# A change to a kernel

A Trainium2 kernel in raw Bass. Each change is traced through the code before it is run; then its result is given, and at the end why.

## The inputs

From the reference program:

~~~python
kernel_name = 'mk_decoder_preln_d1_seqx_r4_5abea3'
~~~

The reference program's inputs, by name, type and shape:

~~~text
x: float32 [32, 128, 512]
ctx_2048: float32 [32, 128, 512]
L0_attn_Wq: float32 [512, 512]
L0_attn_bq: float32 [512]
L0_attn_Wk: float32 [512, 512]
L0_attn_bk: float32 [512]
L0_attn_Wv: float32 [512, 512]
L0_attn_bv: float32 [512]
L0_attn_Wo: float32 [512, 512]
L0_attn_bo: float32 [512]
L0_xattn_wq: float32 [512, 512]
L0_xattn_bq: float32 [512]
L0_xattn_wkv: float32 [1024, 512]
L0_xattn_bkv: float32 [1024]
L0_xattn_wp: float32 [512, 512]
L0_xattn_bp: float32 [512]
L0_ffn_router_w: float32 [64, 512]
L0_ffn_w_gate: float32 [64, 512, 192]
L0_ffn_w_up: float32 [64, 512, 192]
L0_ffn_w_down: float32 [64, 192, 512]
~~~

## The kernel

This version passes the check below. Parts that the changes do not touch are left out, as marked.

~~~python
from contextlib import ExitStack
import numpy as np
import concourse.bass as bass
from concourse import mybir
F32 = mybir.dt.float32
F32R = mybir.dt.float32r
BF16 = mybir.dt.bfloat16
U32 = mybir.dt.uint32
ALU = mybir.AluOpType
ACT = mybir.ActivationFunctionType
AX_X = mybir.AxisListType.X
P = 128
B = 32
D = 512
KT = D // P
H = 16
DH = D // H
NG = 4
GH = H // NG
VW = DH + 1
E = 64
# ... lines 22 to 27 left out
SLOTS = E * CAP
NOWHERE = 2 * SLOTS
SCALE = float(DH) ** -0.5
LN_EPS = 1e-5
ROUND = 1.5 * 2.0 ** 23
# ... lines 33 to 39 stand in the diff
def until(eng, semaphore, value):
    if not isinstance(value, int) or value > 0:
# ... lines 42 to 48 stand in the diff
    def sb(name, shape, dt=F32):
        return st.enter_context(nc.sbuf_tensor(name, shape, dt))
    def sem(name):
        return st.enter_context(nc.semaphore(name))
    with st:
        bank = st.enter_context(nc.psum_tensor("bank", [P, 8, 512], F32))
        def bank_bf16(b):
            return bank[:, b, :].bitcast(BF16)[:, 0:D]
        idf = sb("idf", [P, P])
        idb = sb("idb", [P, P], BF16)
        mask_add = sb("mask_add", [P, P], BF16)
        before = sb("before", [P, P], BF16)
# ... lines 61 to 68 left out
        xq_wT = sb("xq_wT", [P, KT, D], BF16)
        xp_wT = sb("xp_wT", [P, KT, D], BF16)
        xq_ws = sb("xq_ws", [P, KT])
        xp_ws = sb("xp_ws", [P, KT])
# ... lines 73 to 80 stand in the diff
        ctx_sb = sb("ctx_sb", [P, D])
        xn = sb("xn", [P, D])
        xT_hi = sb("xT_hi", [P, KT, P], F32R)
        xT_lo = sb("xT_lo", [P, KT, P], F32R)
        roped = sb("roped", [P, 2 * D])
        qT = sb("qT", [P, NG, P])
        kbd = sb("kbd", [P, NG, GH, P])
        v1 = sb("v1", [P, H, VW])
# ... lines 89 to 91 left out
        att = sb("att", [P, D])
# ... lines 93 to 95 left out
        cT_hi = sb("cT_hi", [P, KT, P], F32R)
        cT_lo = sb("cT_lo", [P, KT, P], F32R)
        xk_sb = sb("xk_sb", [P, D])
        xkbd = sb("xkbd", [P, NG, GH, P])
        xv1 = sb("xv1", [P, H, VW])
        xn2 = sb("xn2", [P, D])
# ... lines 102 to 113 stand in the diff
        chosen = sb("chosen", [P, E], BF16)
        chosen_before = sb("chosen_before", [P, E], BF16)
        slots = sb("slots", [P, TOPK], U32)
        SMALL_AT = [0]
# ... lines 118 to 122 left out
        x_amax, x_s, x_rs = cols(1), cols(1), cols(1)
        o_amax, o_s, o_rs = cols(1), cols(1), cols(1)
        sums = cols(H)
        xsums = cols(H)
# ... lines 127 to 130 left out
        s_const = sem("const_loaded")
        s_wload = [sem(f"weight_loaded_{k}") for k in range(2)]
        s_bload = sem("bias_loaded")
        d_wchain = sem("dve_setup_step")
        s_x_in, s_x_res, s_ctx = sem("x_in_loaded"), sem("x_res_loaded"), sem("ctx_loaded")
        s_x2_stored, s_scatter, s_filled = sem("x2_stored"), sem("rows_scattered"), sem("routed_filled")
        s_init, s_init2 = sem("pool_constants"), sem("fill_row_ready")
        s_wsplit, s_wprep, s_wT, s_wTr = sem("weights_split"), sem("weight_steps"), sem("weight_transposed"), sem("weight_transposes_read")
        p_xT, p_qk, p_v = sem("pe_xT"), sem("pe_qk"), sem("pe_v")
# ... lines 140 to 146 stand in the diff
        p_x3T, p_log, p_pos = sem("pe_x3T"), sem("pe_logits"), sem("pe_positions")
# ... lines 148 to 154 stand in the diff
        d_ln = {k: sem(f"dve_ln_{k}") for k in ln}
        d_xT, d_rope, d_qT = sem("dve_xT"), sem("dve_rope"), sem("dve_qT")
# ... lines 157 to 173 stand in the diff
            for name in ("q", "k", "v", "xk", "xv", "o"):
                W[name] = tuple(matrices.enter_context(nc.sbuf_tensor(f"w_{name}_{part}", [P, KT, D], F32R))
                                for part in ("hi", "lo"))
# ... lines 177 to 208 left out
        def _(sp):
            sp.dma_start(x_in[:, :], x[0]).then_inc(s_x_in, 16)
            for dst, src in ((idf, ident_f), (cos_sb, cos_t), (sin_sb, sin_t), (slot_base, slot0)):
                sp.dma_start(dst[:, :], src).then_inc(s_const, 16)
            for k, src in enumerate((causal, prior)):
                sp.dma_start(att[:, k * P:(k + 1) * P], src).then_inc(s_const, 16)
            sp.dma_start(xq_bs[:, :], xbq.rearrange("(g p) -> p g", p=P),
# ... lines 216 to 221 stand in the diff
                sp.dma_start(STAGE[n % 2][:, :, :], src.rearrange("(t p) n -> p t n", p=P)).then_inc(s_wload[n % 2], 16)
# ... lines 223 to 231 stand in the diff
                sp.dma_start(bias_f[:, 0:D], src.unsqueeze(0).to_broadcast([2, D])).then_inc(s_bload, 16)
            sp.wait_ge(s_init2, 2)
            empty = row[:, :]
            for c in range(4):
                sp.dma_start(routed.rearrange("(e p) c -> p e c", p=CAP)[:, c * 16:(c + 1) * 16, :],
                             empty.unsqueeze(1).to_broadcast([P, 16, ROW])).then_inc(s_filled, 16)
            sp.dma_start(out[B], row[:, 0:D]).then_inc(s_filled, 16)
# ... lines 239 to 248 stand in the diff
                    until(sp, d_x1, at["prev"])
                    sp.dma_start(x_res[:, :], x[at["i"]]).then_inc(s_x_res, 16)
                if with_cross:
                    until(sp, d_x2, at["x2"])
                    sp.dma_start(out[at["i_cross"]], x2[:, :]).then_inc(s_x2_stored, 16)
# ... lines 254 to 258 left out
            sp.wait_ge(p_y, B)
# ... lines 260 to 262 left out
            sp.wait_ge(s_x2_stored, 16 * B)
            sp.wait_ge(s_scatter, 16 * TOPK * B)
            def load_expert(n, e, k, first):
# ... lines 266 to 268 left out
                sp.dma_start(rows[k][:, :], routed_e[e][:, 0:D + 1]).then_inc(s_rows[k], 16)
                sp.dma_start(share[k][:, :], share_of(e), allow_slow_non_contiguous=True).then_inc(s_rows[k], 16)
# ... lines 271 to 277 left out
            sp.wait_ge(s_added, 16 * E)
        @block.tensor
        def _(pe):
            def turn(b, src, done):
                for t in range(KT):
                    last = pe.transpose(bank[:, b, t * P:(t + 1) * P], src[:, t * P:(t + 1) * P], idf[:, :])
                last.then_inc(done, 1)
            def turn_bf16(b, src, done):
# ... lines 286 to 297 stand in the diff
            def project_int8(b, src, w, done):
                for t in range(KT):
                    last = pe.matmul(bank[:, b, :], src[:, t, :], w[:, t, :], start=(t == 0), stop=(t == KT - 1))
                last.then_inc(done, 1)
            def scores(b, g, q, kb, causal_mask, done):
                last = pe.matmul(bank[:, b, :], q[:, g, :], kb[:, g, :, :].rearrange("p j t -> p (j t)"),
                                 start=True, stop=not causal_mask)
                if causal_mask:
                    last = pe.matmul(bank[:, b, :], idb[:, :], mask_add[:, :].unsqueeze(1).to_broadcast([P, GH, P]),
                                     start=False, stop=True)
                last.then_inc(done, 1)
            def turn_probs(b, g, done):
                for j in range(GH):
                    last = pe.transpose(bank[:, b, j * P:(j + 1) * P], probs[:, g, j * P:(j + 1) * P], idf[:, :])
                last.then_inc(done, 1)
            def weigh(b, g, vals, done):
                for j in range(GH):
                    h = g * GH + j
                    at = (h % 8) * VW
                    last = pe.matmul(bank[:, b, at:at + VW], probsT[:, g, j * P:(j + 1) * P], vals[:, h, :],
                                     start=True, stop=True)
                last.then_inc(done, 1)
# ... lines 320 to 325 left out
            def next_xT(ordinal):
                until(pe, d_ln["self"], nth(ordinal, 7, 7))
                until(pe, a_pT, nth(ordinal - 1, 4, 3))
                turn(0, xn, p_xT)
            def body(cur, with_self, with_cross, with_before, last_x):
                prev = cur - 1
                if with_self:
                    until(pe, a_xT, cur)
                    until(pe, d_xT, cur)
                    until(pe, a_xkbd, prev)
                    project(1, xT_hi, xT_lo, "q")
                    until(pe, d_att, nth(prev, 4, 4))
# ... lines 338 to 410 stand in the diff
                        turn_probs(SELF_BANK[g], g, p_pT)
                if with_cross:
                    until(pe, a_o8T, prev)
                    project_int8(7, xo8T, xp_wT, p_xp)
                if with_self:
                    for g in range(2, 4):
                        until(pe, a_exp, nth(cur, 4, g + 1))
                        turn_probs(SELF_BANK[g], g, p_pT)
# ... lines 419 to 441 stand in the diff
                    until(pe, d_aT, cur)
                    project(4, attT_hi, attT_lo, "o").then_inc(p_y, 1)
            pe.wait_ge(s_const, 16 * N_CONST)
            pe.wait_ge(s_init, 9)
            for n, (w8, bias_row) in enumerate(((0, None), (1, None))):
                pe.wait_ge(s_wprep, 6 + n + 1)
                src = roped[:, :].bitcast(BF16).rearrange("p (g n) -> p g n", g=KT) if n == 0 else \
                    rot[:, :].bitcast(BF16).rearrange("p (g n) -> p g n", g=KT)
                for t in range(KT):
                    for g in range(KT):
                        last = pe.transpose(bank_bf16(t)[:, g * P:(g + 1) * P], src[:, g, t * P:(t + 1) * P], idb[:, :])
                last.then_inc(s_wT, 1)
                pe.wait_ge(s_wTr, n + 1)
            pe.wait_ge(s_wprep, 9)
            for g in range(KT):
# ... lines 457 to 463 stand in the diff
            body(1, True, False, False, False)
            body(2, True, True, False, False)
            with pe.Fori(3, B) as cur:
# ... lines 467 to 515 left out
        def _(act):
            def copy(dst, src, done):
                act.activation(dst, src, ACT.Copy).then_inc(done, 1)
# ... lines 519 to 523 left out
            def exponentials(b, g, done):
# ... lines 525 to 528 left out
                last.then_inc(done, 1)
            def flat(t):
                return t[:, :, :].rearrange("p t n -> p (t n)")
            def next_xT(ordinal):
                until(act, p_xT, ordinal)
                until(act, p_v, ordinal - 1)
                copy(flat(xT_hi), bank[:, 0, :], a_xT)
            def cross_exp(g, prev):
                until(act, d_xmax, nth(prev, 4, g + 1))
                until(act, p_pT, nth(prev, 4, 4))
# ... lines 539 to 578 stand in the diff
                        until(act, p_xpT, nth(prev, 4, g + 1))
                        until(act, p_pv, nth(prev, 4, 4))
                        copy(probsT[:, g, :], bank[:, CROSS_BANK[g], :], a_xpT)
                if with_self:
                    for g in range(NG):
                        if with_cross:
                            until(act, p_xpT, nth(prev, 4, g + 1))
                        until(act, d_max, nth(cur, 4, g + 1))
# ... lines 587 to 597 stand in the diff
                        if with_cross:
                            until(act, p_xpv, nth(prev, 4, 4))
                        copy(probsT[:, g, :], bank[:, SELF_BANK[g], :], a_pT)
                    if not last_x:
# ... lines 602 to 609 stand in the diff
                    copy(flat(attT_hi), bank[:, 6, :], a_aT)
                    until(act, p_xkT, cur)
                    until(act, p_xs, nth(prev, 4, 4))
                    spread_keys(1, xkbd, (0, 1))
                if with_cross:
# ... lines 615 to 617 left out
                if with_self:
                    spread_keys(1, xkbd, (2, 3)).then_inc(a_xkbd, 1)
# ... lines 620 to 653 left out
        def _(dve):
            def norm_start(kind, src, m):
                s, c = d_ln[kind], ln[kind]
                dve.bn_stats(c["stats"], src).then_inc(s, 1)
# ... lines 658 to 661 left out
                dve.tensor_scalar(c["v"], c["mv"][:, 1:2], LN_EPS, None, ALU.add).then_inc(s, 1)
            def norm_end(kind, src, dst, m):
                s, c = d_ln[kind], ln[kind]
                until(dve, g_pow[kind], m)
                dve.scalar_tensor_tensor(out=c["t"], in0=c["v"], scalar=c["r0"], in1=c["r0"], op0=ALU.mult,
                                         op1=ALU.mult).then_inc(s, 1)
                until(dve, s, nth(m, 7, 4))
                dve.tensor_scalar(c["u"], c["t"], -0.5, 1.5, ALU.mult, ALU.add).then_inc(s, 1)
                until(dve, s, nth(m, 7, 5))
# ... lines 671 to 689 stand in the diff
                                  hi[:, :, :].rearrange("p t n -> p (t n)").bitcast(F32), ALU.subtract).then_inc(done, 1)
            def group_max(b, g, ready, value, done):
# ... lines 692 to 707 stand in the diff
                dve.scalar_tensor_tensor(out=ok, in0=bank[:, 7, E:2 * E], scalar=float(CAP), in1=m01,
                                         op0=ALU.is_lt, op1=ALU.mult).then_inc(d_r2, 1)
                dve.scalar_tensor_tensor(out=at, in0=bank[:, 7, E:2 * E], scalar=-1.0, in1=slot_base[:, :],
                                         op0=ALU.mult, op1=ALU.add).then_inc(d_r2, 1)
            def route_slots(m):
                s = d_r2
                ok, at, key = (router[:, k, :] for k in (3, 4, 5))
                until(dve, s, nth(m, 6, 2))
                dve.tensor_tensor(key, ok, at, ALU.mult).then_inc(s, 1)
# ... lines 717 to 721 left out
                dve.tensor_scalar(slots[:, :], key8, -1.0, float(NOWHERE), ALU.mult, ALU.add).then_inc(s, 1)
                dve.tensor_tensor(chosen_before[:, :], chosen_before[:, :], chosen[:, :], ALU.add).then_inc(s, 1)
            def next_xT(ordinal):
                until(dve, a_xT, ordinal)
                until(dve, p_v, ordinal - 1)
                low_part(xT_lo, 0, xT_hi, d_xT)
            def rotate(cur):
# ... lines 729 to 736 left out
                dve.tensor_tensor(ro, qk, cos_sb[:, :].unsqueeze(1).to_broadcast([P, heads, DH]),
                                  ALU.mult).then_inc(d_rope, 1)
                dve.tensor_tensor(rt[:, :, 0:hd], qk[:, :, hd:DH],
                                  sin_sb[:, 0:hd].unsqueeze(1).to_broadcast([P, heads, hd]),
                                  ALU.mult).then_inc(d_rope, 1)
                dve.tensor_tensor(rt[:, :, hd:DH], qk[:, :, 0:hd],
                                  sin_sb[:, hd:DH].unsqueeze(1).to_broadcast([P, heads, hd]),
                                  ALU.mult).then_inc(d_rope, 1)
                until(dve, d_rope, nth(cur, 4, 3))
                dve.tensor_tensor(roped[:, :], roped[:, :], rot[:, :], ALU.add).then_inc(d_rope, 1)
            def body(cur, with_self, with_cross, with_before, last_x):
                prev = cur - 1
                if with_cross:
                    until(dve, p_y, prev)
                    until(dve, s_x_res, prev * 16)
                    dve.tensor_tensor(x1[:, :], bank[:, 4, :], x_res[:, :], ALU.add).then_inc(d_x1, 1)
                    until(dve, d_x1, prev)
                    norm_start("cross", x1[:, :], prev)
# ... lines 755 to 766 stand in the diff
                    rotate(cur)
                    if not last_x:
                        until(dve, s_x_in, (cur + 1) * 16)
                        norm_start("self", x_in[:, :], cur + 1)
                if with_before:
                    route_slots(prev - 1)
                if with_self and not last_x:
# ... lines 774 to 804 stand in the diff
                    dve.scalar_tensor_tensor(out=x2[:, :], in0=bank[:, 7, :], scalar=o_s, in1=xp_row[:, :],
                                             op0=ALU.mult, op1=ALU.mult).then_inc(d_x2, 1)
                    until(dve, d_x2, nth(prev, 2, 1))
                    until(dve, g_x1b, prev)
                    dve.tensor_tensor(x2[:, :], x2[:, :], x1[:, :], ALU.add).then_inc(d_x2, 1)
# ... lines 810 to 825 stand in the diff
                if with_cross:
                    route_max(prev)
                    route_choose_rest(prev)
            def self_max(g, cur, with_cross):
                if with_cross:
                    until(dve, a_xexp, nth(cur - 1, 4, g + 1))
                group_max(SELF_BANK[g], g, p_s, nth(cur, 4, g + 1), d_max)
            def route_max(m):
                until(dve, p_log, m)
                dve.tensor_reduce(l_max, bank[:, 7, 0:E], AX_X, ALU.max, negate=True).then_inc(d_r1, 1)
            def route_choose_rest(m):
# ... lines 837 to 841 left out
                dve.reciprocal(e_rs, e_sum).then_inc(s, 1)
# ... lines 843 to 847 left out
                dve.tensor_scalar(t_den, t_sum, e_rs, 1e-20, ALU.mult, ALU.add).then_inc(s, 1)
# ... lines 849 to 851 left out
                dve.reciprocal(t_rd, t_den).then_inc(s, 1)
                dve.tensor_copy(chosen[:, :], m01).then_inc(s, 1)
                until(dve, s, nth(m, 11, 9))
                dve.tensor_tensor(t_f, e_rs, t_rd, ALU.mult).then_inc(s, 1)
                until(dve, s, nth(m, 11, 10))
                dve.scalar_tensor_tensor(out=row[:, D + 1:ROW], in0=ex, scalar=t_f, in1=m01, op0=ALU.mult,
                                         op1=ALU.mult).then_inc(s, 1)
# ... lines 859 to 863 left out
            def chained(instruction):
                step[0] += 1
                instruction.then_inc(d_wchain, 1)
                dve.wait_ge(d_wchain, step[0])
            for n, (name, _) in enumerate(weights_in):
                dve.wait_ge(s_wload[n % 2], 16 * (n // 2 + 1))
                hi, lo = W[name]
# ... lines 871 to 880 stand in the diff
                dve.wait_ge(s_bload, 16 * (n + 1))
                chained(dve.tensor_copy(hi_b, bias_f[:, 0:D]))
                chained(dve.tensor_tensor(lo_b, bias_f[:, 0:D], x1[0:2, :], ALU.subtract))
                chained(dve.tensor_scalar(lo_b, lo_b, pick[:, 1:2], None, ALU.mult))
                dve.scalar_tensor_tensor(out=bias2[name][:, :], in0=x1[0:2, :], scalar=pick[:, 0:1], in1=lo_b,
                                         op0=ALU.mult, op1=ALU.add).then_inc(s_wprep, 1)
                dve.wait_ge(s_wprep, n + 1)
            for n, (src, dst, ws) in enumerate(((STAGE[2], roped, xq_ws), (STAGE[3], rot, xp_ws))):
# ... lines 889 to 897 left out
                dve.tensor_scalar(whole, src[:, :, :], ROUND, None, ALU.subtract).then_inc(s_wprep, 1)
# ... lines 899 to 904 left out
            dve.memset(kbd[:, :, :, :], 0.0).then_inc(d_wchain, 1)
            dve.memset(xkbd[:, :, :, :], 0.0).then_inc(d_wchain, 1)
# ... lines 907 to 920 left out
            def multiply(n, k):
                until(dve, m_silu, n)
                until(dve, m_hT, n - 2)
                dve.tensor_tensor(hidden[k % 2], bank[:, 2 + k % 2, F:2 * F], gated[k % 2],
                                  ALU.mult).then_inc(m_h, 1)
            def scale_output(n, k, use):
# ... lines 927 to 930 left out
                dve.tensor_scalar(scaled_y[k % 2][:, :], bank[:, 6 + k % 2, :], share[k], None,
                                  ALU.mult).then_inc(m_y, 1)
# ... lines 933 to 953 left out
        def _(pool):
# ... lines 955 to 958 left out
            def scatter(m):
# ... lines 960 to 962 left out
                for k in range(TOPK):
                    pool.indirect_dma_start(routed, bass.IndirectOffsetOnAxis(ap=slots[:, k:k + 1], axis=0),
                                            row[:, :], None, bounds_check=SLOTS - 1,
                                            oob_is_err=False).then_inc(s_scatter, 16)
            def number_tokens(m):
                until(pool, s_scatter, nth(m - 1, 16 * TOPK, 16 * TOPK))
                apart(pool)
# ... lines 970 to 977 stand in the diff
                    rsqrt("self", cur + 1)
                if with_before:
                    scatter(prev - 1)
                if with_cross:
# ... lines 982 to 986 left out
            pool.memset(v1[:, :, DH:VW], 1.0).then_inc(s_init, 1)
            pool.memset(xv1[:, :, DH:VW], 1.0).then_inc(s_init, 1)
            pool.memset(row[:, :], 0.0).then_inc(s_init2, 1)
# ... lines 990 to 995 left out
            pool.wait_ge(s_const, 16 * N_CONST)
            for dst, src in ((idb, idf[:, :]), (mask_add, att[:, 0:P]), (before, att[:, P:2 * P])):
                pool.tensor_copy(dst[:, :], src).then_inc(s_init, 1)
# ... lines 999 to 1011 left out
            def add_output(n, k):
# ... lines 1013 to 1015 left out
                pool.indirect_dma_start(out.rearrange("b p d -> (b p) d"),
                                        bass.IndirectOffsetOnAxis(ap=token_of[k % 2], axis=0),
                                        scaled_y[k % 2][:, :], None, bounds_check=TOKENS + P - 1,
                                        oob_is_err=True, compute_op=ALU.add).then_inc(s_added, 16)
# ... lines 1020 to 1024 left out
            pool.wait_ge(s_added, 16 * E)
def tables():
# ... lines 1027 to 1030 left out
    return {
# ... lines 1032 to 1036 left out
        "slot0": np.tile(np.float32(NOWHERE) - CAP * np.arange(E, dtype=np.float32), (P, 1)).astype(np.float32),
    }
def kernel(**inputs):
    from concourse import bacc
    from concourse.bass_utils import run_bass_kernel_spmd
# ... lines 1042 to 1048 stand in the diff
        "xbq": a["L0_xattn_bq"], "xbk": bkv[:D], "xbv": bkv[D:], "xbp": a["L0_xattn_bp"],
        "routerT": a["L0_ffn_router_w"].T, "w_gate": a["L0_ffn_w_gate"], "w_up": a["L0_ffn_w_up"],
        "w_down": a["L0_ffn_w_down"], **tables(),
    }
# ... lines 1053 to 1057 left out
    layer(nc, out=out, **args)
    result = run_bass_kernel_spmd(nc, [{f"in_{k}": v for k, v in arrays.items()}], core_ids=[0])
    return result.results[0]["out"][:B]
~~~

## The check

Each version is built for the chip and then run in the instruction-level simulator with its race detector on. The run must end, and the outputs must be finite and agree with the reference within bounds. A version can fail by a data race, a semaphore race, a deadlock, NaN or inf, wrong values, a read of memory that it has not written, or a refusal by the build. The simulator fills memory that was never written with NaN and refuses most reads of bytes that still belong to an earlier tile.

## Change 1, to the kernel above

~~~diff
--- before.py
+++ after.py
@@ -33,7 +33,7 @@
 QMAX = 127.0
 MASKED = -1e30
 RING = 8
-CROSS_BANK = (0, 4, 5, 1)
+CROSS_BANK = (0, 4, 3, 1)
 SELF_BANK = (2, 6, 0, 4)
 def nth(ordinal, per, j):
     return (ordinal - 1) * per + j
@@ -42,7 +42,7 @@
         eng.wait_ge(semaphore, value)
 def apart(eng):
     eng.nop(nofuse=True)
-def layer(nc, x, ctx_in, qT_w, kT_w, vT_w, oT_w, xkT_w, xvT_w, xq_w, xp_w, bq, bk, bv, bo, xbq, xbk, xbv,
+def layer(nc, x, ctxT_in, qT_w, kT_w, vT_w, oT_w, xkT_w, xvT_w, xq_w, xp_w, bq, bk, bv, bo, xbq, xbk, xbv,
           xbp, routerT, w_gate, w_up, w_down, cos_t, sin_t, ident_f, causal, prior, slot0, out):
     routed = nc.dram_tensor("routed", (SLOTS, ROW), F32).ap()
     st = ExitStack()
@@ -73,8 +73,7 @@
         xq_bs = sb("xq_bs", [P, KT])
         xp_row = sb("xp_row", [P, D])
         xp_bias = sb("xp_bias", [P, D])
-        r_hi = sb("r_hi", [P, KT, E], F32R)
-        r_lo = sb("r_lo", [P, KT, E], F32R)
+        router_w = sb("router_w", [P, KT, E])
         rstep = sb("rstep", [P, 8])
         x_in = sb("x_in", [P, D])
         x_res = sb("x_res", [P, D])
@@ -102,12 +101,12 @@
         xq8 = sb("xq8", [P, D], BF16)
         xq8T = sb("xq8T", [P, KT, P], BF16)
         cq = xk_sb
-        cqT = qT
         xatt = sb("xatt", [P, D])
         xo8, xo8T = xq8, xq8T
         x2 = sb("x2", [P, D])
+        cqT = x2[:, :].rearrange("p (g t) -> p g t", g=NG)
         row = sb("row", [P, ROW])
-        x3T_hi, x3T_lo = cT_hi, cT_lo
+        x3T = xn2[:, :]
         small = sb("small", [P, 128])
         half = sb("half", [P, 1])
         router = sb("router", [P, 8, E])
@@ -140,7 +139,7 @@
         p_qkT = sem("pe_qkT")
         p_s, p_pT, p_pv = sem("pe_scores"), sem("pe_probsT"), sem("pe_pv")
         p_aT, p_y = sem("pe_attT"), sem("pe_y")
-        p_cT, p_xk, p_xv, p_xkT = sem("pe_ctxT"), sem("pe_xk"), sem("pe_xv"), sem("pe_xkT")
+        p_xk, p_xv, p_xkT = sem("pe_xk"), sem("pe_xv"), sem("pe_xkT")
         p_q8T, p_cq, p_cqT = sem("pe_xq8T"), sem("pe_cq"), sem("pe_cqT")
         p_xs, p_xpT, p_xpv = sem("pe_xscores"), sem("pe_xprobsT"), sem("pe_xpv")
         p_o8T, p_xp = sem("pe_xo8T"), sem("pe_xp")
@@ -148,7 +147,7 @@
         a_xT, a_v, a_kbd = sem("act_xT"), sem("act_v"), sem("act_kbd")
         a_exp, a_pT = sem("act_exp"), sem("act_probsT")
         a_aT = sem("act_attT")
-        a_cT, a_xk, a_xv, a_xkbd = sem("act_ctxT"), sem("act_xk"), sem("act_xv"), sem("act_xkbd")
+        a_xk, a_xv, a_xkbd = sem("act_xk"), sem("act_xv"), sem("act_xkbd")
         a_q8T, a_cq, a_cqT = sem("act_xq8T"), sem("act_cq"), sem("act_cqT")
         a_xexp, a_xpT, a_o8T = sem("act_xexp"), sem("act_xprobsT"), sem("act_xo8T")
         a_x3T, a_rexp = sem("act_x3T"), sem("act_router_exp")
@@ -157,17 +156,18 @@
         d_kbd = sem("dve_kbd")
         d_max, d_att = sem("dve_max"), sem("dve_att")
         d_aT, d_x1 = sem("dve_attT"), sem("dve_x1")
-        d_cT = sem("dve_ctxT")
+        d_cqT = sem("dve_cqT")
         d_q8, d_xmax = sem("dve_quant_x"), sem("dve_xmax")
         d_xatt, d_o8, d_x2 = sem("dve_xatt"), sem("dve_quant_o"), sem("dve_x2")
-        d_x3T, d_r1, d_r2 = sem("dve_x3T"), sem("dve_route"), sem("dve_slots")
+        d_r1, d_r2 = sem("dve_route"), sem("dve_slots")
         g_pow = {k: sem(f"pool_rsqrt_{k}") for k in ln}
+        g_cT = sem("pool_ctxT")
         g_x1b, g_tok = sem("pool_x1_bias"), sem("pool_token_number")
         weights_in = (("q", qT_w), ("k", kT_w), ("v", vT_w), ("xk", xkT_w), ("xv", xvT_w), ("o", oT_w))
         STAGE = {0: probs, 1: probsT, 2: kbd[:, :, :, :].rearrange("p g j t -> p g (j t)"),
                  3: xkbd[:, :, :, :].rearrange("p g j t -> p g (j t)")}
         bias_in = (("q", bq), ("k", bk), ("v", bv), ("xk", xbk), ("xv", xbv), ("o", bo))
-        N_CONST = 8 + 3
+        N_CONST = 8 + 4
         bias_f = roped[0:2, :]
         W = {}
         with ExitStack() as matrices:
@@ -216,6 +216,7 @@
                          allow_slow_non_contiguous=True).then_inc(s_const, 16)
             sp.dma_start(xp_bias[:, :], xbp.unsqueeze(0).to_broadcast([P, D])).then_inc(s_const, 16)
             sp.dma_start(pick[:, :], ident_f[0:2, 0:2]).then_inc(s_const, 16)
+            sp.dma_start(router_w[:, :, :], routerT.rearrange("(t p) e -> p t e", p=P)).then_inc(s_const, 16)
             for n, (name, src) in enumerate(weights_in):
                 if n >= 2:
                     sp.wait_ge(s_wsplit, n - 1)
@@ -223,9 +224,6 @@
                 if n == 0:
                     sp.dma_start(STAGE[2][:, :, :], xq_w.rearrange("(g p) n -> p g n", p=P)).then_inc(s_const, 16)
                     sp.dma_start(STAGE[3][:, :, :], xp_w.rearrange("(g p) n -> p g n", p=P)).then_inc(s_const, 16)
-            sp.wait_ge(s_wsplit, len(weights_in) - 1)
-            sp.dma_start(STAGE[0][:, 0, 0:KT * E].rearrange("p (t e) -> p t e", t=KT),
-                         routerT.rearrange("(t p) e -> p t e", p=P)).then_inc(s_wload[0], 16)
             for n, (name, src) in enumerate(bias_in):
                 if n >= 1:
                     sp.wait_ge(s_wprep, n)
@@ -239,10 +237,10 @@
             def body(cur, with_self, with_cross, last_x):
                 prev = cur - 1
                 at = {k: (v if isinstance(v, int) else sp.snap(v)) for k, v in dict(
-                    prev=prev, normed=nth(cur, 7, 7), x2=nth(prev, 2, 2), i=prev, i_cross=cur - 2, i_next=cur).items()}
-                if with_self:
-                    until(sp, p_cT, at["prev"])
-                    sp.dma_start(ctx_sb[:, :], ctx_in[at["i"]]).then_inc(s_ctx, 16)
+                    prev=prev, normed=nth(cur, 7, 7), x2=nth(prev, 2, 2), split=nth(prev, 2, 2), i=prev, i_cross=cur - 2, i_next=cur).items()}
+                if with_self:
+                    until(sp, g_cT, at["split"])
+                    sp.dma_start(ctx_sb[:, :].rearrange("p (t n) -> p t n", t=KT), ctxT_in[at["i"]].rearrange("(t p) n -> p t n", p=P)).then_inc(s_ctx, 16)
                     if not last_x:
                         until(sp, d_ln["self"], at["normed"])
                         sp.dma_start(x_in[:, :], x[at["i_next"]]).then_inc(s_x_in, 16)
@@ -286,12 +284,14 @@
                 for t in range(KT):
                     last = pe.transpose(bank_bf16(b)[:, t * P:(t + 1) * P], src[:, t * P:(t + 1) * P], idb[:, :])
                 last.then_inc(done, 1)
-            def project(b, hi, lo, name):
+            def project(b, hi, lo, name, halfway=None):
                 w_hi, w_lo = W[name]
                 pe.matmul(bank[:, b, :], ones2[:, :], bias2[name][:, :], start=True, stop=False)
                 for t in range(KT):
                     pe.matmul(bank[:, b, :], hi[:, t, :], w_hi[:, t, :], start=False, stop=False)
                     pe.matmul(bank[:, b, :], hi[:, t, :], w_lo[:, t, :], start=False, stop=False)
+                    if t == 1 and halfway:
+                        halfway()
                 for t in range(KT):
                     last = pe.matmul(bank[:, b, :], lo[:, t, :], w_hi[:, t, :], start=False, stop=(t == KT - 1))
                 return last
@@ -338,73 +338,63 @@
                     project(2, xT_hi, xT_lo, "k").then_inc(p_qk, 1)
                 if with_before:
                     positions(prev - 1)
-                if with_self:
-                    until(pe, s_ctx, cur * 16)
-                    turn(5, ctx_sb, p_cT)
-                if with_cross:
+                def quantised_x():
                     until(pe, d_q8, nth(prev, 6, 6))
-                    until(pe, a_x3T, prev - 1)
-                    until(pe, d_x3T, prev - 1)
                     turn_bf16(3, xq8, p_q8T)
+                if with_self:
+                    until(pe, a_aT, prev)
+                    until(pe, d_aT, prev)
+                    project(6, xT_hi, xT_lo, "v", quantised_x if with_cross else None).then_inc(p_v, 1)
+                else:
+                    quantised_x()
+                if with_cross:
                     until(pe, a_q8T, prev)
                     until(pe, d_x1, prev)
                     project_int8(4, xq8T, xq_wT, p_cq)
                 if with_self:
-                    until(pe, a_aT, prev)
-                    until(pe, d_aT, prev)
-                    project(6, xT_hi, xT_lo, "v").then_inc(p_v, 1)
+                    until(pe, g_cT, nth(cur, 2, 2))
+                    until(pe, a_x3T, prev - 1)
+                    project(5, cT_hi, cT_lo, "xk").then_inc(p_xk, 1)
                 if with_cross:
                     until(pe, a_cq, prev)
                     if with_before:
                         until(pe, d_r2, nth(prev - 1, 6, 2))
                     turn(7, cq, p_cqT)
                 if with_self:
-                    until(pe, a_cT, cur)
-                    until(pe, d_cT, cur)
-                    if with_cross:
-                        until(pe, a_q8T, prev)
-                    project(3, cT_hi, cT_lo, "xk").then_inc(p_xk, 1)
-                if with_cross:
-                    until(pe, a_cqT, prev)
-                    until(pe, a_xkbd, prev)
-                    scores(0, 0, cqT, xkbd, False, p_xs)
-                    scores(4, 1, cqT, xkbd, False, p_xs)
-                    scores(5, 2, cqT, xkbd, False, p_xs)
-                    if with_self:
-                        until(pe, d_rope, nth(cur, 4, 3))
-                    scores(1, 3, cqT, xkbd, False, p_xs)
-                if with_self:
                     until(pe, d_rope, nth(cur, 4, 4))
                     turn(2, roped[:, 0:D], p_qkT)
                     until(pe, a_v, cur)
                     turn(6, roped[:, D:2 * D], p_qkT)
                 if with_cross:
-                    for g in range(3):
-                        until(pe, a_xexp, nth(prev, 4, g + 1))
-                        turn_probs(CROSS_BANK[g], g, p_xpT)
+                    until(pe, a_cqT, prev)
+                    until(pe, d_cqT, prev)
+                    until(pe, a_xkbd, prev)
+                    for g in range(NG):
+                        scores(CROSS_BANK[g], g, cqT, xkbd, False, p_xs)
                 if with_self:
                     until(pe, d_qT, cur)
                     until(pe, a_kbd, cur)
                     until(pe, d_kbd, cur)
-                    scores(2, 0, qT, kbd, True, p_s)
-                if with_cross:
-                    until(pe, a_xexp, nth(prev, 4, 4))
-                    turn_probs(CROSS_BANK[3], 3, p_xpT)
-                if with_self:
-                    scores(6, 1, qT, kbd, True, p_s)
+                for g in range(NG):
+                    if with_cross:
+                        until(pe, a_xexp, nth(prev, 4, g + 1))
+                        turn_probs(CROSS_BANK[g], g, p_xpT)
+                    if with_self and g < 2:
+                        scores(SELF_BANK[g], g, qT, kbd, True, p_s)
+                if with_self:
                     until(pe, a_xk, cur)
                 if with_cross:
                     for g in range(NG):
                         until(pe, a_xpT, nth(prev, 4, g + 1))
-                        weigh(3 if g < 2 else 7, g, xv1, p_xpv)
+                        weigh(5 if g < 2 else 7, g, xv1, p_xpv)
                 if with_self:
                     scores(0, 2, qT, kbd, True, p_s)
                     scores(4, 3, qT, kbd, True, p_s)
-                    project(5, cT_hi, cT_lo, "xv").then_inc(p_xv, 1)
+                    project(3, cT_hi, cT_lo, "xv").then_inc(p_xv, 1)
                     turn(1, xk_sb, p_xkT)
                 if with_cross:
                     until(pe, d_o8, nth(prev, 6, 6))
-                    turn_bf16(3, xo8, p_o8T)
+                    turn_bf16(5, xo8, p_o8T)
                 if with_self:
                     for g in range(2):
                         until(pe, a_exp, nth(cur, 4, g + 1))
@@ -419,23 +409,20 @@
                     until(pe, a_xv, cur)
                     for g in range(NG):
                         until(pe, a_pT, nth(cur, 4, g + 1))
-                        weigh(5 if g < 2 else 2, g, v1, p_pv)
+                        weigh(3 if g < 2 else 2, g, v1, p_pv)
                     if not last_x:
                         next_xT(cur + 1)
                 if with_cross:
                     until(pe, d_ln["ffn"], nth(prev, 7, 7))
-                    turn(3, row[:, 0:D], p_x3T)
+                    turn(5, row[:, 0:D], p_x3T)
                 if with_self:
                     until(pe, d_att, nth(cur, 4, 4))
                     turn(6, att, p_aT)
                 if with_cross:
                     until(pe, a_x3T, prev)
-                    until(pe, d_x3T, prev)
                     for t in range(KT):
-                        pe.matmul(bank[:, 7, 0:E], x3T_hi[:, t, :], r_hi[:, t, :], start=(t == 0), stop=False)
-                        pe.matmul(bank[:, 7, 0:E], x3T_hi[:, t, :], r_lo[:, t, :], start=False, stop=False)
-                        last = pe.matmul(bank[:, 7, 0:E], x3T_lo[:, t, :], r_hi[:, t, :], start=False,
-                                         stop=(t == KT - 1))
+                        last = pe.matmul(bank[:, 7, 0:E], x3T[:, t * P:(t + 1) * P], router_w[:, t, :],
+                                         start=(t == 0), stop=(t == KT - 1))
                     last.then_inc(p_log, 1)
                 if with_self:
                     until(pe, a_aT, cur)
@@ -457,7 +444,7 @@
                 last = pe.matmul(bank[:, 5, g * P:(g + 1) * P], ones_f[:, :], xn2[:, g * P:(g + 1) * P],
                                  start=True, stop=True)
             last.then_inc(s_wT, 1)
-            pe.wait_ge(s_wsplit, 7)
+            pe.wait_ge(s_wsplit, len(weights_in))
             pe.wait_ge(s_wprep, 10)
             pe.wait_ge(s_wTr, 3)
             next_xT(1)
@@ -539,40 +526,34 @@
                 exponentials(CROSS_BANK[g], g, a_xexp)
             def body(cur, with_self, with_cross, last_x):
                 prev = cur - 1
-                if with_self:
-                    until(act, p_cT, cur)
-                    until(act, p_xv, prev)
-                    until(act, p_log, prev - 1)
-                    copy(flat(cT_hi), bank[:, 5, :], a_cT)
                 if with_cross:
                     until(act, p_q8T, prev)
                     until(act, p_xp, prev - 1)
                     copy(flat(xq8T), bank_bf16(3), a_q8T)
+                if with_self:
+                    until(act, p_v, cur)
+                    until(act, p_pv, nth(prev, 4, 4))
+                    copy(v1[:, :, 0:DH], bank[:, 6, :].rearrange("p (h d) -> p h d", h=H), a_v)
+                if with_cross:
                     until(act, p_cq, prev)
                     until(act, p_xkT, prev)
                     act.activation(cq[:, :], bank[:, 4, :], ACT.Copy, scale=x_s).then_inc(a_cq, 1)
-                if with_self:
-                    until(act, p_v, cur)
-                    until(act, p_pv, nth(prev, 4, 4))
-                    copy(v1[:, :, 0:DH], bank[:, 6, :].rearrange("p (h d) -> p h d", h=H), a_v)
-                if with_cross:
                     until(act, p_cqT, prev)
-                    until(act, p_s, nth(prev, 4, 4))
-                    for g in range(NG):
+                    until(act, s_x2_stored, (prev - 1) * 16)
+                    for g in (0, 1):
                         last = act.activation(cqT[:, g, :], bank[:, 7, g * P:(g + 1) * P], ACT.Identity,
                                               scale=xq_ws[:, g:g + 1], bias=xq_bs[:, g:g + 1])
                     last.then_inc(a_cqT, 1)
                 if with_self:
                     until(act, p_xk, cur)
                     until(act, p_xkT, prev)
-                    copy(xk_sb[:, :], bank[:, 3, :], a_xk)
-                if with_cross:
-                    for g in range(3):
-                        cross_exp(g, prev)
-                if with_self:
+                    copy(xk_sb[:, :], bank[:, 5, :], a_xk)
                     until(act, p_qkT, nth(cur, 2, 2))
                     until(act, p_s, nth(prev, 4, 4))
                     spread_keys(6, kbd, (0, 1)).then_inc(a_kbd, 1)
+                if with_cross:
+                    for g in range(3):
+                        cross_exp(g, prev)
                 if with_cross:
                     cross_exp(3, prev)
                     for g in range(NG):
@@ -587,11 +568,11 @@
                         exponentials(SELF_BANK[g], g, a_exp)
                     until(act, p_xv, cur)
                     until(act, p_xpv, nth(prev, 4, 4))
-                    copy(xv1[:, :, 0:DH], bank[:, 5, :].rearrange("p (h d) -> p h d", h=H), a_xv)
+                    copy(xv1[:, :, 0:DH], bank[:, 3, :].rearrange("p (h d) -> p h d", h=H), a_xv)
                 if with_cross:
                     until(act, p_o8T, prev)
                     until(act, p_cq, prev)
-                    copy(flat(xo8T), bank_bf16(3), a_o8T)
+                    copy(flat(xo8T), bank_bf16(5), a_o8T)
                 if with_self:
                     for g in range(NG):
                         until(act, p_pT, nth(cur, 4, g + 1))
@@ -602,8 +583,7 @@
                         next_xT(cur + 1)
                 if with_cross:
                     until(act, p_x3T, prev)
-                    until(act, p_xv, cur if with_self else prev)
-                    copy(flat(x3T_hi), bank[:, 3, :], a_x3T)
+                    copy(x3T, bank[:, 5, :], a_x3T)
                 if with_self:
                     until(act, p_aT, cur)
                     until(act, p_y, prev)
@@ -671,19 +651,19 @@
                 dve.tensor_tensor(c["r"], c["u"], c["r0"], ALU.mult).then_inc(s, 1)
                 until(dve, s, nth(m, 7, 6))
                 dve.tensor_scalar(dst, src, c["mv"][:, 0:1], c["r"], ALU.subtract, ALU.mult).then_inc(s, 1)
-            def quantise(src, tmp, dst, amax, scale, rscale, s, m, dst_free=None, dst_value=0):
+            def find_scale(src, amax, scale, rscale, s, m):
                 dve.tensor_reduce(amax, src, AX_X, ALU.max, apply_absolute_value=True).then_inc(s, 1)
                 until(dve, s, nth(m, 6, 1))
                 dve.tensor_scalar(scale, amax, 1.0 / QMAX, 1e-8, ALU.mult, ALU.max).then_inc(s, 1)
                 until(dve, s, nth(m, 6, 2))
                 dve.reciprocal(rscale, scale).then_inc(s, 1)
+            def quantise(src, tmp, dst, rscale, s, m, free, free_value):
                 until(dve, s, nth(m, 6, 3))
                 dve.tensor_scalar(tmp, src, rscale, ROUND, ALU.mult, ALU.add).then_inc(s, 1)
                 until(dve, s, nth(m, 6, 4))
                 dve.tensor_scalar(tmp, tmp, ROUND + QMAX, ROUND - QMAX, ALU.min, ALU.max).then_inc(s, 1)
                 until(dve, s, nth(m, 6, 5))
-                if dst_free is not None:
-                    until(dve, dst_free, dst_value)
+                until(dve, free, free_value)
                 dve.tensor_scalar(dst, tmp, ROUND, None, ALU.subtract).then_inc(s, 1)
             def low_part(dst, b, hi, done):
                 dve.tensor_tensor(dst[:, :, :].rearrange("p t n -> p (t n)"), bank[:, b, :],
@@ -692,16 +672,15 @@
                 until(dve, ready, value)
                 dve.tensor_reduce(negmax[:, g * GH:(g + 1) * GH], bank[:, b, :].rearrange("p (j k) -> p j k", j=GH),
                                   AX_X, ALU.max, negate=True).then_inc(done, 1)
-            def average(banks, dst, total, done, m, ready):
-                for half_ in range(2):
-                    until(dve, ready, nth(m, 4, 2 + 2 * half_))
-                    o = bank[:, banks[half_], 0:8 * VW].rearrange("p (h d) -> p h d", h=8)
-                    t = total[:, 8 * half_:8 * half_ + 8]
-                    dve.reciprocal(t, o[:, :, DH]).then_inc(done, 1)
-                    until(dve, done, nth(m, 4, 2 * half_ + 1))
-                    dve.tensor_tensor(dst[:, 256 * half_:256 * half_ + 256].rearrange("p (h d) -> p h d", h=8),
-                                      o[:, :, 0:DH], t.unsqueeze(2).to_broadcast([P, 8, DH]),
-                                      ALU.mult).then_inc(done, 1)
+            def average(half_, b, dst, total, done, m, ready):
+                until(dve, ready, nth(m, 4, 2 + 2 * half_))
+                o = bank[:, b, 0:8 * VW].rearrange("p (h d) -> p h d", h=8)
+                t = total[:, 8 * half_:8 * half_ + 8]
+                dve.reciprocal(t, o[:, :, DH]).then_inc(done, 1)
+                until(dve, done, nth(m, 4, 2 * half_ + 1))
+                dve.tensor_tensor(dst[:, 256 * half_:256 * half_ + 256].rearrange("p (h d) -> p h d", h=8),
+                                  o[:, :, 0:DH], t.unsqueeze(2).to_broadcast([P, 8, DH]),
+                                  ALU.mult).then_inc(done, 1)
             def slot_candidates(m):
                 m01, ok, at = (router[:, k, :] for k in (2, 3, 4))
                 until(dve, p_pos, m)
@@ -755,12 +734,8 @@
                     norm_end("cross", x1[:, :], xn2[:, :], prev)
                     until(dve, d_ln["cross"], nth(prev, 7, 7))
                     until(dve, a_cq, prev - 1)
-                    quantise(xn2[:, :], xatt[:, :], xq8[:, :], x_amax, x_s, x_rs, d_q8, prev, p_o8T, prev - 1)
-                if with_self:
-                    until(dve, a_cT, cur)
-                    until(dve, p_xv, prev)
-                    until(dve, p_log, prev - 1)
-                    low_part(cT_lo, 5, cT_hi, d_cT)
+                    find_scale(xn2[:, :], x_amax, x_s, x_rs, d_q8, prev)
+                    quantise(xn2[:, :], xatt[:, :], xq8[:, :], x_rs, d_q8, prev, p_o8T, prev - 1)
                 if with_before:
                     slot_candidates(prev - 1)
                 if with_self:
@@ -774,31 +749,43 @@
                     until(dve, p_xT, cur)
                     norm_end("self", x_in[:, :], xn[:, :], cur + 1)
                 if with_cross:
-                    until(dve, a_exp, nth(prev, 4, 4))
-                    for g in range(NG):
-                        group_max(CROSS_BANK[g], g, p_xs, nth(prev, 4, g + 1), d_xmax)
+                    until(dve, p_cqT, prev)
+                    until(dve, s_x2_stored, (prev - 1) * 16)
+                    for g in (2, 3):
+                        last = dve.tensor_scalar(cqT[:, g, :], bank[:, 7, g * P:(g + 1) * P], xq_ws[:, g:g + 1],
+                                                 xq_bs[:, g:g + 1], ALU.mult, ALU.add)
+                    last.then_inc(d_cqT, 1)
                 if with_self:
                     until(dve, p_qkT, nth(cur, 2, 1))
                     until(dve, p_s, nth(prev, 4, 4))
-                    if with_cross:
-                        until(dve, p_xs, nth(prev, 4, 4))
                     dve.tensor_scalar(qT[:, :, :].rearrange("p g t -> p (g t)"), bank[:, 2, :], SCALE, None,
                                       ALU.mult).then_inc(d_qT, 1)
+                if with_cross:
+                    until(dve, a_exp, nth(prev, 4, 4))
+                    for g in (0, 1):
+                        group_max(CROSS_BANK[g], g, p_xs, nth(prev, 4, g + 1), d_xmax)
+                if with_self:
                     until(dve, p_qkT, nth(cur, 2, 2))
                     for j in (2, 3):
                         last = dve.tensor_copy(kbd[j * DH:(j + 1) * DH, :, j, :],
                                                bank[j * DH:(j + 1) * DH, 6, :].rearrange("p (g t) -> p g t", g=NG))
                     last.then_inc(d_kbd, 1)
+                if with_cross:
+                    for g in (2, 3):
+                        group_max(CROSS_BANK[g], g, p_xs, nth(prev, 4, g + 1), d_xmax)
+                if with_self:
                     for g in range(2):
                         self_max(g, cur, with_cross)
                 if with_cross:
-                    average((3, 7), xatt, xsums, d_xatt, prev, p_xpv)
+                    average(0, 5, xatt, xsums, d_xatt, prev, p_xpv)
+                    average(1, 7, xatt, xsums, d_xatt, prev, p_xpv)
+                    until(dve, d_xatt, nth(prev, 4, 4))
+                    find_scale(xatt[:, :], o_amax, o_s, o_rs, d_o8, prev)
                 if with_self:
                     for g in range(2, NG):
                         self_max(g, cur, with_cross)
                 if with_cross:
-                    until(dve, d_xatt, nth(prev, 4, 4))
-                    quantise(xatt[:, :], xn2[:, :], xo8[:, :], o_amax, o_s, o_rs, d_o8, prev, p_q8T, prev)
+                    quantise(xatt[:, :], xn2[:, :], xo8[:, :], o_rs, d_o8, prev, p_q8T, prev)
                     until(dve, p_xp, prev)
                     until(dve, s_x2_stored, (prev - 1) * 16)
                     until(dve, d_o8, nth(prev, 6, 6))
@@ -810,16 +797,14 @@
                     until(dve, d_x2, nth(prev, 2, 2))
                     norm_start("ffn", x2[:, :], prev)
                 if with_self:
-                    average((5, 2), att, sums, d_att, cur, p_pv)
+                    average(0, 3, att, sums, d_att, cur, p_pv)
                 if with_cross:
                     until(dve, s_scatter, nth(prev - 1, 16 * TOPK, 16 * TOPK))
                     norm_end("ffn", x2[:, :], row[:, 0:D], prev)
-                if with_self and not last_x:
-                    next_xT(cur + 1)
-                if with_cross:
-                    until(dve, a_x3T, prev)
-                    low_part(x3T_lo, 3, x3T_hi, d_x3T)
-                if with_self:
+                if with_self:
+                    average(1, 2, att, sums, d_att, cur, p_pv)
+                    if not last_x:
+                        next_xT(cur + 1)
                     until(dve, a_aT, cur)
                     until(dve, p_y, prev)
                     low_part(attT_lo, 6, attT_hi, d_aT)
@@ -871,10 +856,6 @@
                 chained(dve.tensor_copy(hi[:, :, :], STAGE[n % 2][:, :, :]))
                 dve.tensor_tensor(lo[:, :, :], STAGE[n % 2][:, :, :], hi[:, :, :].bitcast(F32),
                                   ALU.subtract).then_inc(s_wsplit, 1)
-            dve.wait_ge(s_wload[0], 16 * 4)
-            staged = STAGE[0][:, 0, 0:KT * E].rearrange("p (t e) -> p t e", t=KT)
-            chained(dve.tensor_copy(r_hi[:, :, :], staged))
-            dve.tensor_tensor(r_lo[:, :, :], staged, r_hi[:, :, :].bitcast(F32), ALU.subtract).then_inc(s_wsplit, 1)
             dve.wait_ge(s_const, 16 * N_CONST)
             hi_b, lo_b = x1[0:2, :].bitcast(F32R), x2[0:2, :]
             for n, (name, _) in enumerate(bias_in):
@@ -970,8 +951,19 @@
                 pool.tensor_scalar(row[:, D:D + 1], row[:, D:D + 1], float(P), None, ALU.add).then_inc(g_tok, 1)
             def body(cur, with_self, with_cross, with_before, last_x):
                 prev = cur - 1
+                if with_self:
+                    until(pool, s_ctx, cur * 16)
+                    until(pool, p_xv, prev)
+                    apart(pool)
+                    pool.tensor_copy(cT_hi[:, :, :].rearrange("p t n -> p (t n)"), ctx_sb[:, :]).then_inc(g_cT, 1)
                 if with_cross:
                     rsqrt("cross", prev)
+                if with_self:
+                    until(pool, g_cT, nth(cur, 2, 1))
+                    pool.tensor_tensor(cT_lo[:, :, :].rearrange("p t n -> p (t n)"), ctx_sb[:, :],
+                                       cT_hi[:, :, :].rearrange("p t n -> p (t n)").bitcast(F32),
+                                       ALU.subtract).then_inc(g_cT, 1)
+                if with_cross:
                     until(pool, d_ln["cross"], nth(prev, 7, 7))
                     pool.tensor_tensor(x1[:, :], x1[:, :], xp_bias[:, :], ALU.add).then_inc(g_x1b, 1)
                 if with_self and not last_x:
@@ -1042,7 +1034,7 @@
     a = {k: np.asarray(v) for k, v in inputs.items()}
     wkv, bkv = a["L0_xattn_wkv"], a["L0_xattn_bkv"]
     arrays = {
-        "x": a["x"], "ctx_in": a["ctx_2048"],
+        "x": a["x"], "ctxT_in": a["ctx_2048"].transpose(0, 2, 1),
         "qT_w": a["L0_attn_Wq"].T, "kT_w": a["L0_attn_Wk"].T, "vT_w": a["L0_attn_Wv"].T, "oT_w": a["L0_attn_Wo"].T,
         "xkT_w": wkv[:D].T, "xvT_w": wkv[D:].T, "xq_w": a["L0_xattn_wq"], "xp_w": a["L0_xattn_wp"],
         "bq": a["L0_attn_bq"], "bk": a["L0_attn_bk"], "bv": a["L0_attn_bv"], "bo": a["L0_attn_bo"],
~~~

### Trace

1. Hunks in order.
- `CROSS_BANK` becomes (0, 4, 3, 1).
- `ctx_in` becomes `ctxT_in`, transposed on the host.
- `r_hi`/`r_lo` give way to the fp32 `router_w`.
- `cqT` aliases `x2`; `x3T` aliases `xn2`.
- Removed: `p_cT`, `a_cT`, `d_cT`, `d_x3T`. Added: `d_cqT`, `g_cT`. `N_CONST` = 12.
- SP: `router_w` loads on `s_const`; the staged router load goes; the ctx load waits on `g_cT`.
- PE: `project` gains `halfway`; the body is reordered; xk moves to bank 5, xv to 3, cross weigh to 5/7, xo8T and x3T to 5, self weigh to 3/2; fp32 router matmuls; `s_wsplit` wait 6.
- ACT: the cT copy goes; it writes `cqT` groups 0 and 1 from bank 7; banks are renamed.
- DVE: `quantise` and `average` are split; it writes `cqT` groups 2 and 3 from bank 7; two `low_part` calls and the router split go.
- Pool: writes `cT_hi` and `cT_lo`.

2. Counts. DMAs on `s_const`: 4 + 2 + `xq_bs` + `xp_bias` + `pick` + `router_w` + 2 STAGE = 12, equal to `N_CONST`. `s_wsplit` now receives 6 increments and PE waits for 6. `g_cT` takes 2 per trip: SP waits `nth(prev,2,2)` = 0, 2, 4 for cur = 1, 2, 3, and PE waits 2, 4, 6. Pool's overwrite of `cT_hi` waits `p_xv >= prev`, the last reader. These counts agree.

3. Bank 7 after `turn(7, cq, p_cqT)`. The readers are now two engines.
- ACT: `until(act, p_cqT, prev)`, `until(act, s_x2_stored, (prev - 1) * 16)`, then activations on `bank[:, 7, g * P:(g + 1) * P]`, g = 0, 1, columns 0 to 255.
- DVE: `until(dve, p_cqT, prev)`, `until(dve, s_x2_stored, (prev - 1) * 16)`, then `tensor_scalar` on the same bank, g = 2, 3, columns 256 to 511.
Both cover all 128 partitions. Does any wait order one after the other? `a_cqT` and `d_cqT` are waited on only by PE, before the cross scores.

4. Transitive order, cur = 2, prev = 1. DVE's earlier waits in the body: `p_y >= 1`, `s_x_res`, `d_x1`, the norm waits, `a_cq >= 0`, the `d_q8` waits, `p_o8T >= 0`, the rope and `s_x_in` waits, `p_xT >= 2`, then `p_cqT >= 1`. `p_cqT >= 1` implies `a_cq >= 1`, which ACT posts before its bank 7 reads, so it does not cover them. ACT's earlier waits: `p_q8T`, `p_xp`, `p_v`, `p_pv`, `p_cq`, `p_xkT`, `p_cqT`; PE posts these before it has waited on `d_cqT`. Lines 729 to 736 of `rotate` are left out; it stands on the q/k projection. In the printed lines both engines are released by the same increment, `p_cqT` = 1. The same holds at cur = 17 (value 16) and on the final cross trip (value 32). The Trainium skill, "PSUM — Partial Sum Buffer", states that two engines on one bank and quadrant at once collide, ScalarE read against VectorE read included, even at disjoint columns. This is a PSUM bank conflict present from cur = 2 on.

5. Bank 6, ACT `spread_keys(6, kbd, (0, 1))` against DVE's copies for j = 2, 3. DVE reads partitions 64 to 127; the body of `spread_keys` is left out. With j = 0, 1 and DH = 32 the partitions are 0 to 63, other quadrants, which that page allows. The contrast with step 3 is that bank 7 is split by column.

6. Bank 5. `project(5, ..., "xk")` at cur waits `a_x3T >= prev - 1`, the x3T copy of the previous body, which is the last reader. At cur = 1 the set-up reader is covered by `s_wTr >= 3`. Cross weigh into 5 follows `until(pe, a_xk, cur)`. `turn_bf16(5, xo8)` waits `d_o8` = 6·prev, after DVE's `average(0, 5, ...)` through `d_xatt`. `turn(5, row)` against ACT's xo8T copy: `until(pe, a_o8T, prev)` comes earlier. Each handover has its wait.

7. Bank 3. `quantised_x` writes it in the middle of the v group in bank 6; a transpose clears bits only of its own bank, so the v sum survives. The previous reader, `average(0, 3, att, ...)` of cur − 1, is covered by `until(pe, d_att, nth(prev, 4, 4))` in self trips; in the last trip by the `d_att` wait before `turn(6, att)` in the prior body. Cross scores g = 2 follow `a_q8T >= prev`. `project(3, ..., "xv")` follows `a_xpT` up to 4·prev. Self weigh follows `a_xv >= cur`. No gap here.

8. Bank 1, cross scores g = 3. The explicit `d_rope` wait is replaced by `until(pe, d_rope, nth(cur, 4, 4))` earlier, which is stronger. Bank 4, g = 1, follows `a_cq`. Bank 0, g = 0, follows `a_xT` and `d_xT`.

9. `cqT` in `x2`. The writes wait for the store of the old `x2`; the ffn `norm_end` read of `x2` precedes `p_x3T` of the earlier body, hence `p_cqT`. DVE's later write of `x2` waits `p_xp >= prev`, after the cross scores, since matmuls complete in order. The set-up use `lo_b` ends with `s_wprep`. That alias holds.

10. `qT`. With `cqT` moved out, dropping the `p_xs` wait leaves only the self scores as readers, and `p_s >= nth(prev,4,4)` stays.

11. `x3T` in `xn2`. ACT's copy waits `p_x3T`, which follows `d_ln["ffn"]`, after `quantise` finished with `xn2` as tmp (`d_o8` waited to 6·prev). The next DVE write of `xn2` follows `p_y >= prev`; PE issues the router matmuls before the o projection that posts `p_y`. Ordered.

12. Split `quantise`. `find_scale(xatt)` follows `d_xatt` = 4·prev, and each of `d_q8`, `d_o8` still gets six increments per trip. `o_s` is rewritten only after the prior `d_x2` waits. ACT's `x_s` read follows `p_cq`, which descends from `d_q8`.

13. Deadlock? PE's qk turns need `d_rope` and `a_v`, both posted before the engines' `p_cqT` waits. ACT's `a_kbd` needs only `p_qkT`. DVE: cqT, qT, maxima 0 and 1, kbd, maxima 2 and 3, needing `p_xs`, which needs `a_cqT` and `d_cqT`. `cross_exp` needs `d_xmax`, not PE's later work. Pool's `cT_hi` wait `p_xv >= prev` belongs to the earlier body. No cycle forms.

14. Legality. Pool's new operands are all SBUF. The DVE `tensor_scalar` has one PSUM tensor and two fp32 pointer scalars. Whether Pool may write float32r, the Trainium skill does not say; a refusal there is possible but unsupported by any line. SBUF grows by 1024 − 2048 bytes, a decrease.

15. Weighing. The unordered ACT and DVE reads of bank 7 in steps 3 and 4 exist on every schedule as a missing order, first at cur = 2. A build refusal of the Pool float32r write would come earlier but is only conceivable. The forecast is a data race, a PSUM bank conflict on bank 7.

Verdict before the run: it fails with a data race (chance of passing: 22 in 100).

### Result

The version failed with a data race.

~~~text
PsumBankConflict: PSUM bank conflict (core 0): Activation READ(bank) and the earlier DVE READ(bank) both use PSUM bank 7, partitions 0-31, and nothing orders them: the earlier instruction is DVE instruction #122 and engine Activation is only synchronized with DVE instructions through #109.
Prior Instruction I-2816 : DVE TensorScalarPtr out=[dt.float32@x2_set+384:[[512, 128], [1, 128]]] in=[dt.float32@bank_set+3968:[[4096, 128], [1, 128]], dt.float32@xq_ws_set+3:[[4, 128], [1, 1]], dt.float32@xq_bs_set+3:[[4, 128], [1, 1]]] op0=AluOpType.mult reverse0=False op1=AluOpType.add reverse1=False apply_transpose=False is_tensor_scalar_addr=False is_scalar_tensor_tensor=False is_tensor_tensor_scan=False negate_second_output=False  update:S[dve_cqT]++1
Current Instruction I-2018 : ACT Activation wait:S[pe_cqT]>=1 out=[dt.float32@x2_set:[[512, 128], [1, 128]]] in=[dt.float32@bank_set+3584:[[4096, 128], [1, 128]], dt.float32@xq_bs_set:[[4, 128], [1, 1]], dt.float32@xq_ws_set:[[4, 128], [1, 1]], 0] func=ActivationFunctionType.Identity 
~~~

## Trying a fix

Steps 3 and 4 found this. DVE instruction #122 (I-2816) is the g = 3 `tensor_scalar`, at bank offset 3968 = 7·512 + 384; ACT's I-2018 is g = 0, at 3584. ACT knows DVE only through #109. DVE must wait for `a_cqT`, posted after ACT's bank 7 reads.

~~~diff
--- before.py
+++ after.py
@@ -751,4 +751,5 @@
                 if with_cross:
                     until(dve, p_cqT, prev)
+                    until(dve, a_cqT, prev)
                     until(dve, s_x2_stored, (prev - 1) * 16)
                     for g in (2, 3):
~~~

ACT posts `a_cqT` once per cross trip on its g = 1 activation, so the count `prev` fits and both its bank 7 reads precede DVE's. ACT's path there needs no DVE work behind the new wait, so no cycle appears. The next `a_cqT` increment follows `p_cqT`, hence PE's `d_cqT` wait. No memory is added. The main risk is a later fault that the early stop hid, in the reordered banks or in left-out lines. Chance of passing: 82 in 100.

The patched version passed the check.

The run confirms the cause and the order; the patched version was not run on a chip. The patch cures the fault: `a_cqT` covers both ACT reads of bank 7 before DVE's first. It gives up the overlap of the two halves of this evacuation. By the printed lines, ACT waiting on `d_cqT` instead would order them too, with the same loss. The other hunks passed only together.

## Why change 1 failed

In the original kernel ScalarE alone read all four groups, so its own queue kept the accesses to bank 7 on one engine. The rule comes from the Trainium skill, "PSUM — Partial Sum Buffer": two engines may not access one bank and quadrant at once, reads included. On a chip, reads that overlap raise an error (the run completes with status 1004) and mostly return wrong data.

The trace in hindsight. The forecast of the trace was right, and steps 3 and 4 decided it.

Step 13 is false in "ACT's `a_kbd` needs only `p_qkT`": `until(act, p_s, nth(prev, 4, 4))` stands before it as well, and in ACT's order so do the waits on `p_cqT`, `p_xk` and `p_xkT`. PE posts all of these without waiting for `a_kbd` of that trip, so the conclusion that no cycle forms holds, and the patched version ran to its end.

The doubt on Pool's float32r write is settled for the build, which accepted it. Step 4 rested on left-out lines of `rotate`, step 5 on the left-out `spread_keys` and a guess of its partitions; the patched version keeps those lines, and the simulator raised no conflict on bank 6.

To carry over. When the evacuation of one PSUM result is split between ScalarE and VectorE, check that the two parts lie in different banks or different 32-partition quadrants, or that a semaphore orders them; a split by columns of one bank does not keep them apart, and accesses that overlap in time collide even when both only read.
